# A change to a kernel

A Trainium2 kernel in raw Bass. Each change is traced through the code before it is run; then its result is given, and at the end why.

## The inputs

The reference program's inputs, by name, type and shape:

~~~text
x: float32 [16, 128, 512]
ctx_2048: float32 [16, 128, 512]
mask_BxS2_ik0: int32 [16, 128]
mask_Bx1xSxS2_ff0: float32 [16, 1, 128, 128]
mask_BxS2_bf1: bool [16, 128]
L0_xattn_q_w: float32 [512, 512]
L0_xattn_q_b: float32 [512]
L0_xattn_kv_w: float32 [512, 1024]
L0_xattn_kv_b: float32 [1024]
L0_xattn_out_w: float32 [512, 512]
L0_xattn_out_b: float32 [512]
L0_xattn_postnorm_w: float32 [512]
L0_xattn_mlp_w1: float32 [512, 2048]
L0_xattn_mlp_b1: float32 [2048]
L0_xattn_mlp_w2: float32 [2048, 512]
L0_xattn_mlp_b2: float32 [512]
L1_xattn_Wq: float32 [512, 512]
L1_xattn_bq: float32 [512]
L1_xattn_Wk: float32 [512, 128]
L1_xattn_bk: float32 [128]
L1_xattn_Wv: float32 [512, 128]
L1_xattn_bv: float32 [128]
L1_xattn_Wo: float32 [512, 512]
L1_xattn_bo: float32 [512]
L1_xattn_gamma: float32 [512]
L1_xattn_beta: float32 [512]
L2_xattn_ln1_w: float32 [512]
L2_xattn_ln1_b: float32 [512]
L2_xattn_q_w: float32 [512, 512]
L2_xattn_q_b: float32 [512]
L2_xattn_k_w: float32 [512, 512]
L2_xattn_k_b: float32 [512]
L2_xattn_v_w: float32 [512, 512]
L2_xattn_v_b: float32 [512]
L2_xattn_cproj_w: float32 [512, 512]
L2_xattn_cproj_b: float32 [512]
L2_xattn_ln2_w: float32 [512]
L2_xattn_ln2_b: float32 [512]
L2_xattn_fc_w: float32 [512, 2048]
L2_xattn_fc_b: float32 [2048]
L2_xattn_proj_w: float32 [2048, 512]
L2_xattn_proj_b: float32 [512]
L3_xattn_q_w: float32 [512, 512]
L3_xattn_q_b: float32 [512]
L3_xattn_kv_w: float32 [512, 1024]
L3_xattn_kv_b: float32 [1024]
L3_xattn_out_w: float32 [512, 512]
L3_xattn_out_b: float32 [512]
L3_xattn_postnorm_w: float32 [512]
L3_xattn_mlp_w1: float32 [512, 2048]
L3_xattn_mlp_b1: float32 [2048]
L3_xattn_mlp_w2: float32 [2048, 512]
L3_xattn_mlp_b2: float32 [512]
~~~

## The kernel

This version passes the check below. Parts that the changes do not touch are left out, as marked.

~~~python
from contextlib import ExitStack
import numpy as np
import concourse.bass as bass
from concourse import mybir
ALU = mybir.AluOpType
ACT = mybir.ActivationFunctionType
AX = mybir.AxisListType
F32 = mybir.dt.float32
F32R = mybir.dt.float32r
BF16 = mybir.dt.bfloat16
I32 = mybir.dt.int32
U8 = mybir.dt.uint8
P = 128
B = 16
PAIRS = B // 2
D = 512
FB = D // P
HID = 4 * D
NBLK = HID // P
ROWB = 4
GROUPS = B // ROWB
MASKED = -1e30
KB = 256
LATENT, GQA, CROSS = "latent", "gqa", "cross"
class Layer:
    def __init__(self, n, kind, first_round, first_use, homes, probs, blocks):
        self.n, self.kind = n, kind
        self.b0, self.p0, self.r0, self.u0 = B * n, PAIRS * n, first_round, first_use
        self.per_pair = 2 if kind == CROSS else 4
        self.rounds = PAIRS * self.per_pair
        self.segs = 2 if kind == LATENT else 4
        self.seg = D // self.segs
        self.scale = {LATENT: 1.0 / 32, GQA: 0.25, CROSS: float(np.float32(1.0) / np.sqrt(32).astype(np.float32))}[kind]
        self.eps = 1e-5 if kind == CROSS else 1e-6
        self.homes, self.probs = homes, probs
        self.mlp = kind != GQA
        self.blocks = blocks
    def round(self, p, k):
        return self.r0 + p * self.per_pair + k
    def use(self, p, k):
        return self.u0 + p * self.per_pair + k
    def root(self, b, k=0):
        return {0: b, 1: B + 2 * b + k, 2: 3 * B + b, 3: 4 * B + b}[self.n]
class Mlp:
    def __init__(self, m, y, first_use):
        self.m, self.y, self.g0, self.u0 = m, y, GROUPS * m, first_use
def build(nc, ins, out):
    L = [Layer(0, LATENT, 0, 0, {"k": (0, 1), "v": (2, 3), "q": (4, 5), "o": (6, 7)}, 12,
# ... lines 49 to 54 left out
    M = {0: Mlp(0, L[0], 32), 2: Mlp(1, L[2], 84), 3: Mlp(2, L[3], 120)}
    ctx = ExitStack()
    with ctx:
        def sb(name, shape, dt):
            return ctx.enter_context(nc.sbuf_tensor(name, shape, dt))
        def sem(name):
            return ctx.enter_context(nc.semaphore(name))
        C_KB = 76
        with nc.sbuf_tensor("plain_low", [P, 8 * 2048], F32) as plain_low, \
                nc.sbuf_tensor("plain_high", [P, 8 * 2048], F32) as plain_high, \
                nc.sbuf_tensor("plain_work", [P, C_KB * KB], F32) as plain_work:
# ... lines 66 to 68 left out
        def shaped(v, shape):
            names = "abcd"[:len(shape)]
            if len(shape) == 1:
                return v
            return v.rearrange(f"p ({' '.join(names)}) -> p {' '.join(names)}", **dict(zip(names[1:], shape[1:])))
        def work(t, at_kb, *shape):
            at, n = int(at_kb * KB), int(np.prod(shape))
            return shaped(t[2][:, at:at + n], shape)
        def slots(t, s, *shape):
            at, n = (s % 8) * 2048, int(np.prod(shape))
            return shaped(t[s // 8][:, at:at + n], shape)
        W = [slots(rounded, s, 2048) for s in range(16)]
        XC = work(rounded, 0, 2, FB, 4 * P)
        KT_L = work(rounded, 16, 2, 4, 4 * P)
        KT_G = [work(rounded, 16 + 4 * h, 2, 2, 2 * P) for h in range(2)]
        KT_C = work(rounded, 16, 2, 4, 2 * P)
        QT = work(rounded, 48, 2, 4, 2 * P)
        V_L = [work(plain, 32 + 8 * h, 4, D) for h in range(2)]
        V_C = [work(plain, 32 + 4 * h, 2, D) for h in range(2)]
        V_G = [work(plain, 32 + 2 * h, 8, 2, 32) for h in range(2)]
        x_nat = work(plain, 56, 2, D)
        stage = work(plain, 56, FB, 4 * P)
        qk_mask = work(plain, 60, 2, 2, P)
        hidden = work(plain, 64, 2, D)
        wide_bias = work(plain, 68, D)
# ... lines 94 to 101 left out
        UT = work(rounded, 0, 2, FB, D)
        G = work(rounded, 16, 4, 2, D)
# ... lines 104 to 107 left out
        def prob(y):
            return [slots(plain, y.probs + h, 4, D) for h in range(2)]
        def prob_t(y):
            return work(plain, 36, 4, D) if y.kind == GQA else slots(plain, y.probs + 2, 4, D)
        def heads_t(y):
            return slots(rounded, 15 if y.kind == GQA else y.probs + 3, 2, 2, 4, P)
        ident = sb("ident", [P, P], F32)
        cols = sb("columns", [P, 4, 44], F32)
        ones_row = sb("ones_row", [P, P], BF16)
        neg_max = sb("neg_max", [P, 2, 4, 4], F32)
        row_sum = sb("row_sum", [P, 2, 4, 4], F32)
        inv_sum = sb("inv_sum", [P, 2, 4, 4], F32)
# ... lines 120 to 128 left out
        PS = ctx.enter_context(nc.psum_tensor("banks", [P, 8, D], F32))
        def rows(name):
            return nc.dram_tensor(name, [B, P, D], F32).ap()
# ... lines 132 to 136 left out
        ctx_split = nc.dram_tensor("ctx_split", [PAIRS, P, 2, FB, 2 * P], F32).ap()
        def group_of(t, g):
            return t[ROWB * g:ROWB * (g + 1)].rearrange("r p n -> p r n")
        filled = [sem(f"filled{i}") for i in range(4)]
        evac = [sem(f"evacuated{i}") for i in range(4)]
        s_filled = [sem(f"scores_filled{i}") for i in range(4)]
        s_free = [sem(f"scores_free{i}") for i in range(4)]
        hi_done = sem("hi_done")
        ident_zero, ones_zero, ident_done, consts, cols_loaded = sem("ident_zero"), sem("ones_zero"), sem("ident_done"), sem("consts"), sem("cols_loaded")
        maxed, exped, inverted, normed = sem("maxed"), sem("exped"), sem("inverted"), sem("normed")
        mask_loaded, mask_ready = sem("mask_loaded"), sem("mask_ready")
        qk_loaded = [sem(f"qk_mask_loaded{i}") for i in range(2)]
# ... lines 149 to 165 left out
        def wait(eng, s, value):
            if value > 0:
                eng.wait_ge(s, value)
        ring = {}
        def bank(key):
            return PS[:, 4 + ring[key] % 4, :]
        def begin(pe, key):
            n = len(ring)
            ring[key] = n
            wait(pe, evac[n % 4], n // 4)
            return PS[:, 4 + n % 4, :]
        def filled_by(key):
            return filled[ring[key] % 4]
        def evac_of(key):
            return evac[ring[key] % 4]
        def wait_filled(eng, key):
            eng.wait_ge(filled[ring[key] % 4], ring[key] // 4 + 1)
        def wait_evac(eng, key):
            eng.wait_ge(evac[ring[key] % 4], ring[key] // 4 + 1)
        hi_at = {}
        def hi_count(key):
            hi_at[key] = len(hi_at) + 1
            return 1
        def wait_hi(dve, key):
            dve.wait_ge(hi_done, hi_at[key])
        def col(y, i):
            return cols[:, y.n, i:i + 1]
        def of_round(y, k):
            return (k, 0) if y.kind == CROSS else (k % 2, k // 2)
        def stored_count(gb):
            return 16 * (gb // 2 + 1)
        def h_count(y, b):
            return 16 * ((B * (y.n - 1) + b) // 2 + 1)
        def c_index(y, p):
            return PAIRS * (y.n - 1) + p
        def mask_index(y, p):
            return PAIRS * {0: 0, 2: 1, 3: 2}[y.n] + p
        def aff_index(y, p, i):
            return 2 * p + i
        def v_last(y, p):
            return ("V", y.n, p, {LATENT: 3, GQA: 0, CROSS: 1}[y.kind])
        tile_table, first_tile, count = {}, {}, 0
        def attention_tiles(y):
# ... lines 209 to 214 left out
            for i, name in enumerate("qo" if y.kind == GQA else "kvqo"):
# ... lines 216 to 218 left out
                for f in range(FB):
                    t.append((a[i, f], D, W[hi][:, f * D:(f + 1) * D], W[lo][:, f * D:(f + 1) * D], y.scale if name == "q" else None))
            return t
        def mlp_tiles(y):
            t = []
            a = ins[f"mlp_w{y.n}"]
            for j in range(NBLK):
                s = y.blocks[j]
                t.append((a[j, 0], D, W[s][:, 0:D], W[s][:, D:2 * D], None))
                t.append((a[j, 1], D, W[s][:, 2 * D:3 * D], W[s][:, 3 * D:4 * D], None))
            return t
# ... lines 230 to 234 left out
        def load_tile(sp, key, i):
            n = first_tile[key] + i
            src, width = tile_table[key][i][:2]
            wait(sp, tile_split, n - 1)
            sp.dma_start(raw[:, n % 2, 0:width], src).then_inc(raw_loaded[n % 2], 16)
        def split_tile(pool, key, i):
            n = first_tile[key] + i
            src, width, hi, lo, scale = tile_table[key][i]
            buf = raw[:, n % 2, 0:width]
            pool.wait_ge(raw_loaded[n % 2], 16 * (n // 2 + 1))
            if scale is not None:
                pool.tensor_scalar(buf, buf, scale, 1.0, ALU.mult, ALU.mult).then_inc(raw_scaled, 1)
                pool.wait_ge(raw_scaled, scale_order.index((key, i)) + 1)
            pool.tensor_copy(hi, buf).then_inc(tile_hi, 1)
            pool.wait_ge(tile_hi, n + 1)
            pool.tensor_tensor(lo, buf, hi.bitcast(F32), ALU.subtract).then_inc(tile_split, 1)
        def tiles_ready(pe, key, i):
            pe.wait_ge(tile_split, first_tile[key] + i + 1)
        def three_passes(pe, dst, lhs, rhs, first, last):
            for n, (i, j) in enumerate(((1, 0), (0, 1), (0, 0))):
                mm = pe.matmul(dst, lhs(i), rhs(j), start=first and n == 0, stop=last and n == 2, skip_group_check=True)
            return mm
        def weight(y, name, h, f, lo, hi):
            if name in ("gk", "gv"):
                at = 1024 * h + 256 * f + (P if name == "gv" else 0)
                return W[10][:, at + lo:at + hi]
            return W[y.homes[name][h]][:, f * D + lo:f * D + hi]
        def pe_weights(pe, y, name):
            if y.n == 0 and name != "o":
                pe.wait_ge(head_ready, "kqv".index(name) + 1)
            elif y.kind == GQA:
                tiles_ready(pe, ("a", 1), {"kv": 3, "q": 7, "o": 11}[name])
            else:
                tiles_ready(pe, ("a", y.n), 3 if y.n == 0 else 4 * "kvqo".index(name) + 3)
        def pe_inputs(pe, y, p):
            if y.n == 0:
                pe.wait_ge(xc_ready, p + 1)
                return
            pe.wait_ge(c_loaded, 16 * (c_index(y, p) + 1))
            if y.kind == CROSS:
                pe.wait_ge(aff_split, 2 * p + 2)
            else:
                wait_evac(pe, ("X", y.n, p, 0))
                wait_evac(pe, ("X", y.n, p, 1))
        def pe_turn_x(pe, y, p):
            for i in range(2):
                dst = begin(pe, ("X", y.n, p, i))
                pe.wait_ge(x_loaded[i], 16 * (c_index(y, p) + 1))
                for f in range(FB):
                    mm = pe.transpose(dst[:, f * P:(f + 1) * P], x_nat[:, i, f * P:(f + 1) * P], ident[:, :])
                mm.then_inc(filled_by(("X", y.n, p, i)), 1)
# ... lines 286 to 306 left out
        def pe_queries(pe, y, p, i):
            if p == 0:
                pe_weights(pe, y, "q")
            key = ("Q", y.n, p, i)
            dst = begin(pe, key)
            for j in range(2):
                t = 2 * i + j
                for f in range(FB):
                    mm = three_passes(pe, dst[:, j * 256:j * 256 + 256], lambda h: weight(y, "q", h, f, t * P, t * P + P),
                                      lambda h: XC[:, h, f, 2 * P:4 * P], f == 0, f == FB - 1)
            mm.then_inc(filled_by(key), 1)
# ... lines 318 to 332 left out
        def pe_scores(pe, y, p, k):
            b, s = of_round(y, k)
            u = y.use(p, k)
            n_blk = 4 if y.kind == CROSS else 2
            if y.kind == GQA:
# ... lines 338 to 348 left out
            for i in range(n_blk):
                c = n_blk * s + i
                for r in range(4):
                    if i == 0:
                        wait(pe, s_free[r], u)
                    part = slice(32 * r, 32 * r + 32)
                    if y.kind == LATENT:
                        key_t = lambda h: KT_L[part, h, c, :].rearrange("p (x b n) -> p x b n", x=2, b=2)[:, :, b, :]
                    elif y.kind == GQA:
                        key_t = lambda h: KT_G[p % 2][part, h, :, b * P:(b + 1) * P]
                    else:
                        key_t = lambda h: KT_C[part, h, c, b * P:(b + 1) * P]
                    dst = PS[:, r, i * width:(i + 1) * width]
                    if y.kind != CROSS:
                        dst = dst.rearrange("p (x n) -> p x n", x=2)
                    mm = three_passes(pe, dst, lambda h: QT[part, h, c, b * P:(b + 1) * P], key_t, i == 0, y.kind == GQA and i == n_blk - 1)
                    if y.kind == GQA and i == n_blk - 1:
                        mm.then_inc(s_filled[r], 1)
            if y.kind != GQA:
                pe.wait_ge(mask_ready, mask_index(y, p) + 1)
                for r in range(4):
                    part = slice(32 * r, 32 * r + 32)
                    dst = PS[:, r, :].rearrange("p (i n) -> p i n", i=n_blk)[:, :, 0:P]
                    pe.matmul(dst, ones_row[part, :], mask_row[part, p % 2, b, :].unsqueeze(1).broadcast_to([32, n_blk, P]),
                              start=False, stop=True, skip_group_check=True).then_inc(s_filled[r], 1)
        def pe_turn_probs(pe, y, p, k):
            R = y.round(p, k)
            pr = prob(y)[R % 2]
            for r in range(4):
                key = ("T", R, r)
                dst = begin(pe, key)
                pe.wait_ge(normed, 4 * R + r + 1)
                for t in range(4):
                    mm = pe.transpose(dst[:, t * P:(t + 1) * P], pr[:, r, t * P:(t + 1) * P], ident[:, :])
                mm.then_inc(filled_by(key), 1)
        def pe_attend(pe, y, p, k):
            R = y.round(p, k)
# ... lines 386 to 423 left out
        def pe_turn_u(pe, m, g, f):
            key = ("u", m.g0 + g, f)
            dst = begin(pe, key)
            if f == 0:
                pe.wait_ge(u_loaded, 16 * (m.g0 + g + 1))
            for r in range(ROWB):
                mm = pe.transpose(dst[:, r * P:(r + 1) * P], u_nat[:, r, f * P:(f + 1) * P], ident[:, :])
            mm.then_inc(filled_by(key), 1)
# ... lines 432 to 486 left out
            pe_scores(pe, y, 0, 0)
            pe_queries(pe, y, 0, 1)
            pe_values(pe, y, 0, 0)
            for p in range(PAIRS):
                more = p + 1 < PAIRS
                pe_scores(pe, y, p, 1)
                pe_turn_probs(pe, y, p, 0)
                if more:
                    pe_turn_x(pe, y, p + 1)
                if p:
                    pe_out(pe, y, 2 * p - 1)
                pe_attend(pe, y, p, 0)
                if more:
                    pe_keys(pe, y, p + 1, 0)
                pe_scores(pe, y, p, 2)
                pe_turn_probs(pe, y, p, 1)
                if more:
                    pe_queries(pe, y, p + 1, 0)
                pe_attend(pe, y, p, 1)
                pe_scores(pe, y, p, 3)
                pe_turn_probs(pe, y, p, 2)
                if more:
                    pe_values(pe, y, p + 1, 0)
                pe_attend(pe, y, p, 2)
                if more:
                    pe_scores(pe, y, p + 1, 0)
                pe_turn_probs(pe, y, p, 3)
                pe_out(pe, y, 2 * p)
                pe_attend(pe, y, p, 3)
                if more:
                    pe_queries(pe, y, p + 1, 1)
            pe_out(pe, y, B - 1)
        def pe_cross(pe, y):
            pe_turn_x(pe, y, 0)
            for i in range(2):
                pe_keys(pe, y, 0, i)
            for i in range(2):
                pe_queries(pe, y, 0, i)
            pe_scores(pe, y, 0, 0)
            for i in range(2):
                pe_values(pe, y, 0, i)
            for p in range(PAIRS):
                more = p + 1 < PAIRS
                pe_scores(pe, y, p, 1)
                pe_turn_probs(pe, y, p, 0)
                if more:
                    pe_turn_x(pe, y, p + 1)
                pe_attend(pe, y, p, 0)
                if more:
                    for i in range(2):
                        pe_keys(pe, y, p + 1, i)
                    for i in range(2):
                        pe_queries(pe, y, p + 1, i)
                else:
                    for f in range(FB):
                        pe_turn_u(pe, M[y.n], 0, f)
                if p:
                    pe_out(pe, y, 2 * p - 1)
                if more:
                    pe_scores(pe, y, p + 1, 0)
                pe_turn_probs(pe, y, p, 1)
                pe_out(pe, y, 2 * p)
                pe_attend(pe, y, p, 1)
                if more:
                    for i in range(2):
                        pe_values(pe, y, p + 1, i)
            pe_out(pe, y, B - 1)
        def pe_mlp(pe, m):
            y = m.y
            def up(g, j):
                if j == 0:
                    for f in range(FB):
                        if y.kind == CROSS:
                            pe.wait_ge(aff_split, 2 * PAIRS + FB * g + f + 1)
                        else:
                            wait_evac(pe, ("u", m.g0 + g, f))
                if g == 0:
                    tiles_ready(pe, ("m", y.n), 2 * j)
                key = ("h", m.g0 + g, j)
                dst = begin(pe, key)
                home = W[y.blocks[j]]
                for f in range(FB):
                    mm = three_passes(pe, dst, lambda h: home[:, h * D + f * P:h * D + (f + 1) * P], lambda h: UT[:, h, f, :],
                                      f == 0, f == FB - 1)
                mm.then_inc(filled_by(key), 1)
            def down(g, j):
                if g == 0:
                    tiles_ready(pe, ("m", y.n), 2 * j + 1)
                pe.wait_ge(g_ready, (m.g0 + g) * NBLK + j + 1)
                home = W[y.blocks[j]]
                for r in range(ROWB):
                    if j == 0:
                        wait(pe, s_free[r], m.u0 + g)
                    mm = three_passes(pe, PS[:, r, :], lambda h: G[:, j % 4, h, r * P:(r + 1) * P],
                                      lambda h: home[:, (2 + h) * D:(3 + h) * D], j == 0, j == NBLK - 1)
                    if j == NBLK - 1:
                        mm.then_inc(s_filled[r], 1)
                if j < NBLK - 1:
                    mm.then_inc(down_done, 1)
            for g in range(GROUPS):
                for j in range(NBLK):
                    up(g, j)
                    if j >= 2:
                        down(g, j - 2)
                if g + 1 < GROUPS:
                    for f in range(FB):
                        pe_turn_u(pe, m, g + 1, f)
                elif y.n < 3:
                    pe_turn_x(pe, L[y.n + 1], 0)
                down(g, NBLK - 2)
                down(g, NBLK - 1)
        def act_copy(act, key, dst):
            wait_filled(act, key)
            act.activation(dst, bank(key), ACT.Copy).then_inc(evac_of(key), 1)
        def act_probs(act, y, p, k, r):
            R = y.round(p, k)
            act_copy(act, ("T", R, r), prob_t(y)[:, r, :])
        def act_exp(act, y, p, k, r):
            R = y.round(p, k)
            pr = prob(y)[R % 2]
            act.wait_ge(maxed, 4 * R + r + 1)
            for g in range(y.segs):
                part = slice(g * y.seg, (g + 1) * y.seg)
                src = pr[:, r, part] if y.kind == GQA else PS[:, r, part]
                last = act.activation(pr[:, r, part], src, ACT.Exp, bias=neg_max[:, R % 2, r, g:g + 1],
                                      accum_out=row_sum[:, R % 2, r, g:g + 1])
            last.then_inc(exped if y.kind == GQA else s_free[r], 1)
        def act_heads(act, y, p, k):
            R = y.round(p, k)
            b, s = of_round(y, k)
            key = ("O", R)
            ot = heads_t(y)
            n_blk = 4 if y.kind == CROSS else 2
            wait_filled(act, key)
            for i in range(n_blk):
                c = n_blk * s + i
                last = act.activation(ot[:, b, 0, c, :], bank(key)[:, i * P:(i + 1) * P], ACT.Identity, bias=col(y, 8 + c))
            last.then_inc(hi_done, hi_count(key))
        def act_keys(act, y, p, i):
            key = ("K", y.n, p, i)
            wait_filled(act, key)
            if y.kind == LATENT:
                act.activation(KT_L[:, 0, i, :], bank(key), ACT.Identity, bias=col(y, 4 + i)).then_inc(hi_done, hi_count(key))
            elif y.kind == GQA:
                act.activation(k_sum, bank(key)[:, 0:2 * P], ACT.Identity, bias=col(y, 4)).then_inc(k_summed, 1)
                act.wait_ge(k_summed, p + 1)
                act.activation(KT_G[p % 2][:, 0, 0, :], k_sum, ACT.Copy, scale=even[:, 0:1])
                act.activation(KT_G[p % 2][:, 0, 1, :], k_sum, ACT.Copy, scale=odd[:, 0:1]).then_inc(hi_done, hi_count(key))
            else:
                for j in range(2):
                    t = 2 * i + j
                    last = act.activation(KT_C[:, 0, t, :], bank(key)[:, j * 256:j * 256 + 256], ACT.Identity, bias=col(y, 4 + t))
                last.then_inc(hi_done, hi_count(key))
        def act_queries(act, y, p, i):
            key = ("Q", y.n, p, i)
            wait_filled(act, key)
            for j in range(2):
                t = 2 * i + j
                last = act.activation(QT[:, 0, t, :], bank(key)[:, j * 256:j * 256 + 256], ACT.Identity, bias=col(y, t))
            last.then_inc(hi_done, hi_count(key))
        def act_values(act, y, p, i):
            key = ("V", y.n, p, i)
            if y.kind == GQA:
                if p == 0:
                    act.wait_ge(v_zeroed, 1)
                wait_filled(act, key)
                src = bank(key)[:, 0:2 * P].rearrange("p (x e d) -> p x e d", e=2, d=16)
                act.activation(V_G[p % 2][:, :, 0, 0:16], src[:, :, 0, :], ACT.Copy)
                act.activation(V_G[p % 2][:, :, 1, 16:32], src[:, :, 1, :], ACT.Copy).then_inc(evac_of(key), 1)
            else:
                if y.n == 3 and p == 0:
                    act.wait_ge(m_stored, 64 * (M[2].g0 + GROUPS))
                act_copy(act, key, (V_L if y.kind == LATENT else V_C)[p % 2][:, i, :])
        def act_x(act, y, p, i):
            key = ("X", y.n, p, i)
            wait_filled(act, key)
            if y.kind == CROSS:
                wait(act, aff_split, 2 * p + i - 1)
                for f in range(FB):
                    last = act.activation(affine[:, i, f * P:(f + 1) * P], bank(key)[:, f * P:(f + 1) * P], ACT.Identity,
                                          bias=col(y, 24 + f), scale=col(y, 20 + f))
                last.then_inc(evac_of(key), 1)
            else:
                act.activation(XC[:, 0, :, 2 * P + i * P:2 * P + (i + 1) * P], bank(key).rearrange("p (f n) -> p f n", f=FB),
                               ACT.Copy).then_inc(hi_done, hi_count(key))
        def act_stage(act, p):
            act.wait_ge(stage_loaded, 16 * (p + 1))
            if p:
                wait_filled(act, ("V", 0, p - 1, 3))
                act.wait_ge(ctx_stored, 16 * p)
            for f in range(0, FB, 2):
                act.activation(XC[:, 0, f:f + 2, :], stage[:, f:f + 2, :], ACT.Copy).then_inc(xc_hi, 1)
        def act_turn_u(act, m, g, f):
            key, y = ("u", m.g0 + g, f), m.y
            wait_filled(act, key)
            if y.kind == CROSS:
                wait(act, aff_split, 2 * PAIRS + FB * g + f - 1)
                act.activation(affine[:, f % 2, :], bank(key), ACT.Identity, bias=col(y, 16 + f), scale=col(y, 12 + f)).then_inc(evac_of(key), 1)
            else:
                act.activation(UT[:, 0, f, :], bank(key), ACT.Copy, scale=col(y, 12 + f)).then_inc(hi_done, hi_count(key))
        def act_round(act, y, p, k, turned, between):
            if turned:
                act_probs(act, y, *turned, 0)
            if k is not None:
                act_exp(act, y, p, k, 0)
            if turned:
                act_probs(act, y, *turned, 2)
            if k is not None:
                act_exp(act, y, p, k, 1)
            between()
            if k is not None:
                act_exp(act, y, p, k, 2)
                act_exp(act, y, p, k, 3)
        def nothing():
            pass
        def act_latent(act, y):
            if y.n == 0:
                act.wait_ge(consts, N_CONSTS)
                act_stage(act, 0)
                for i, name in enumerate("kqv"):
                    act.wait_ge(head_loaded[name], 16)
                    act.activation(W[y.homes[name][0]], head_w[name], ACT.Copy, scale=y.scale if name == "q" else 1.0).then_inc(head_hi, 1)
            act_keys(act, y, 0, 0)
            act_keys(act, y, 0, 1)
            act_queries(act, y, 0, 0)
            act_round(act, y, 0, 0, None, nothing)
            act_keys(act, y, 0, 2)
            act_keys(act, y, 0, 3)
            act_queries(act, y, 0, 1)
            act_values(act, y, 0, 0)
            act_values(act, y, 0, 2)
            for p in range(PAIRS):
                more = p + 1 < PAIRS
                def inputs():
                    if more and y.n:
                        act_x(act, y, p + 1, 0)
                        act_x(act, y, p + 1, 1)
                    elif more:
                        act_stage(act, p + 1)
                act_round(act, y, p, 1, (p, 0), inputs)
                act_heads(act, y, p, 0)
                if more:
                    act_keys(act, y, p + 1, 0)
                    act_keys(act, y, p + 1, 1)
                act_round(act, y, p, 2, (p, 1), nothing)
                if more:
                    act_queries(act, y, p + 1, 0)
                else:
                    act_turn_u(act, M[y.n], 0, 0)
                    act_turn_u(act, M[y.n], 0, 1)
                act_heads(act, y, p, 1)
                if more:
                    act_values(act, y, p + 1, 0)
                act_round(act, y, p, 3, (p, 2), nothing)
                if more:
                    act_keys(act, y, p + 1, 2)
                else:
                    act_turn_u(act, M[y.n], 0, 2)
                    act_turn_u(act, M[y.n], 0, 3)
                act_heads(act, y, p, 2)
                if more:
                    act_keys(act, y, p + 1, 3)
                act_round(act, y, p + 1, 0 if more else None, (p, 3), nothing)
                act_heads(act, y, p, 3)
                if more:
                    act_queries(act, y, p + 1, 1)
                    act_values(act, y, p + 1, 2)
        def act_gqa(act, y):
            act_keys(act, y, 0, 0)
            act_queries(act, y, 0, 0)
            act_round(act, y, 0, 0, None, nothing)
            act_queries(act, y, 0, 1)
            act_values(act, y, 0, 0)
            act.wait_ge(m_stored, 64 * GROUPS)
            for p in range(PAIRS):
                more = p + 1 < PAIRS
                def inputs():
                    if more:
                        act_x(act, y, p + 1, 0)
                        act_x(act, y, p + 1, 1)
                act_round(act, y, p, 1, (p, 0), inputs)
                act_heads(act, y, p, 0)
                if more:
                    act_keys(act, y, p + 1, 0)
                act_round(act, y, p, 2, (p, 1), nothing)
                if more:
                    act_queries(act, y, p + 1, 0)
                act_heads(act, y, p, 1)
                act_round(act, y, p, 3, (p, 2), nothing)
                if more:
                    act_values(act, y, p + 1, 0)
                act_heads(act, y, p, 2)
                act_round(act, y, p + 1, 0 if more else None, (p, 3), nothing)
                act_heads(act, y, p, 3)
                if more:
                    act_queries(act, y, p + 1, 1)
        def act_cross(act, y):
            act_x(act, y, 0, 0)
            act_x(act, y, 0, 1)
            for i in range(2):
                act_keys(act, y, 0, i)
            for i in range(2):
                act_queries(act, y, 0, i)
            act_round(act, y, 0, 0, None, nothing)
            act_values(act, y, 0, 0)
            for p in range(PAIRS):
                more = p + 1 < PAIRS
                def inputs():
                    if more:
                        act_x(act, y, p + 1, 0)
                        act_x(act, y, p + 1, 1)
                act_round(act, y, p, 1, (p, 0), inputs)
                act_heads(act, y, p, 0)
                if more:
                    for i in range(2):
                        act_keys(act, y, p + 1, i)
                    for i in range(2):
                        act_queries(act, y, p + 1, i)
                else:
                    for f in range(FB):
                        act_turn_u(act, M[y.n], 0, f)
                act_round(act, y, p + 1, 0 if more else None, (p, 1), nothing)
                act_heads(act, y, p, 1)
                if more:
                    act_values(act, y, p + 1, 0)
        def act_mlp(act, m):
            y = m.y
            for g in range(GROUPS):
                for j in range(NBLK):
                    key = ("h", m.g0 + g, j)
                    wait_filled(act, key)
                    wait(act, g_ready, (m.g0 + g) * NBLK + j - 1)
                    act.activation(gelu[:, j % 2, :], bank(key), ACT.Gelu_apprx_tanh, bias=col(y, 28 + j)).then_inc(evac_of(key), 1)
                if g + 1 < GROUPS:
                    for f in range(FB):
                        act_turn_u(act, m, g + 1, f)
                elif y.n < 3:
                    act_x(act, L[y.n + 1], 0, 0)
                    act_x(act, L[y.n + 1], 0, 1)
        def dve_max(dve, y, p, k, r):
            R, u = y.round(p, k), y.use(p, k)
            dve.wait_ge(s_filled[r], u + 1)
            src = PS[:, r, :]
            if y.kind == GQA:
                pr = prob(y)[R % 2]
                b = of_round(y, k)[0]
                if k == 0 and r == 0:
                    dve.wait_ge(qk_loaded[p % 2], 16 * (p // 2 + 1))
                dve.tensor_tensor(pr[:, r, :].rearrange("p (u n) -> p u n", u=4), src.rearrange("p (u n) -> p u n", u=4),
                                  qk_mask[:, p % 2, b, :].unsqueeze(1).broadcast_to([P, 4, P]), ALU.add).then_inc(s_free[r], 1)
                dve.wait_ge(s_free[r], u + 1)
                src = pr[:, r, :]
            dve.tensor_reduce(neg_max[:, R % 2, r, 0:y.segs], src.rearrange("p (g n) -> p g n", g=y.segs), AX.X, ALU.max,
                              negate=True).then_inc(maxed, 1)
        def dve_copy(dve, key, dst):
            wait_filled(dve, key)
            dve.tensor_copy(dst, bank(key)).then_inc(evac_of(key), 1)
        def dve_probs(dve, y, p, k, r):
            dve_copy(dve, ("T", y.round(p, k), r), prob_t(y)[:, r, :])
        def dve_invert(dve, y, p, k):
            R, u = y.round(p, k), y.use(p, k)
            for half in range(2):
                for r in (2 * half, 2 * half + 1):
                    if y.kind == GQA:
                        dve.wait_ge(exped, 4 * (R - y.r0) + r + 1)
                    else:
                        dve.wait_ge(s_free[r], u + 1)
                dve.reciprocal(inv_sum[:, R % 2, 2 * half:2 * half + 2, 0:y.segs],
                               row_sum[:, R % 2, 2 * half:2 * half + 2, 0:y.segs]).then_inc(inverted, 1)
        def dve_round(dve, y, p, k, turned, between):
            if k is not None:
                dve_max(dve, y, p, k, 0)
                dve_max(dve, y, p, k, 1)
            if turned:
                dve_probs(dve, y, *turned, 1)
            if k is not None:
                dve_max(dve, y, p, k, 2)
                dve_max(dve, y, p, k, 3)
            if turned:
                dve_probs(dve, y, *turned, 3)
            between()
            if k is not None:
                dve_invert(dve, y, p, k)
        def dve_heads(dve, y, p, k):
            R = y.round(p, k)
            b, s = of_round(y, k)
            key = ("O", R)
            ot = heads_t(y)
            n_blk = 4 if y.kind == CROSS else 2
            wait_hi(dve, key)
            for i in range(n_blk):
                c = n_blk * s + i
                last = dve.scalar_tensor_tensor(out=ot[:, b, 1, c, :], in0=bank(key)[:, i * P:(i + 1) * P], scalar=col(y, 8 + c),
                                                in1=ot[:, b, 0, c, :].bitcast(F32), op0=ALU.add, op1=ALU.subtract)
            last.then_inc(evac_of(key), 1)
        def dve_keys(dve, y, p, i):
            key = ("K", y.n, p, i)
            wait_hi(dve, key)
            if y.kind == LATENT:
                dve.scalar_tensor_tensor(out=KT_L[:, 1, i, :], in0=bank(key), scalar=col(y, 4 + i), in1=KT_L[:, 0, i, :].bitcast(F32),
                                         op0=ALU.add, op1=ALU.subtract).then_inc(evac_of(key), 1)
            elif y.kind == GQA:
                for e, keep in enumerate((even, odd)):
                    last = dve.scalar_tensor_tensor(out=KT_G[p % 2][:, 1, e, :], in0=k_sum, scalar=keep[:, 0:1],
                                                    in1=KT_G[p % 2][:, 0, e, :].bitcast(F32), op0=ALU.mult, op1=ALU.subtract)
                last.then_inc(evac_of(key), 1)
            else:
                for j in range(2):
                    t = 2 * i + j
                    last = dve.scalar_tensor_tensor(out=KT_C[:, 1, t, :], in0=bank(key)[:, j * 256:j * 256 + 256], scalar=col(y, 4 + t),
                                                    in1=KT_C[:, 0, t, :].bitcast(F32), op0=ALU.add, op1=ALU.subtract)
                last.then_inc(evac_of(key), 1)
        def dve_queries(dve, y, p, i):
            key = ("Q", y.n, p, i)
            wait_hi(dve, key)
            for j in range(2):
                t = 2 * i + j
                last = dve.scalar_tensor_tensor(out=QT[:, 1, t, :], in0=bank(key)[:, j * 256:j * 256 + 256], scalar=col(y, t),
                                                in1=QT[:, 0, t, :].bitcast(F32), op0=ALU.add, op1=ALU.subtract)
            last.then_inc(evac_of(key), 1)
        def dve_values(dve, y, p, i):
            if y.n == 3 and p == 0:
                dve.wait_ge(m_stored, 64 * (M[2].g0 + GROUPS))
            dve_copy(dve, ("V", y.n, p, i), (V_L if y.kind == LATENT else V_C)[p % 2][:, i, :])
        def dve_x(dve, y, p, i):
            key = ("X", y.n, p, i)
            at = 2 * P + i * P
            if y.kind == CROSS:
                wait_evac(dve, key)
                four = affine[:, i, :].rearrange("p (f n) -> p f n", f=FB)
                dve.tensor_copy(XC[:, 0, :, at:at + P], four).then_inc(aff_hi, 1)
                dve.wait_ge(aff_hi, 2 * p + i + 1)
                dve.tensor_tensor(XC[:, 1, :, at:at + P], four, XC[:, 0, :, at:at + P].bitcast(F32), ALU.subtract).then_inc(aff_split, 1)
            else:
                wait_hi(dve, key)
                dve.tensor_tensor(XC[:, 1, :, at:at + P], bank(key).rearrange("p (f n) -> p f n", f=FB),
                                  XC[:, 0, :, at:at + P].bitcast(F32), ALU.subtract).then_inc(evac_of(key), 1)
        def dve_stage(dve, p):
            for f in range(0, FB, 2):
                dve.wait_ge(xc_hi, 2 * p + f // 2 + 1)
                last = dve.tensor_tensor(XC[:, 1, f:f + 2, :], stage[:, f:f + 2, :], XC[:, 0, f:f + 2, :].bitcast(F32), ALU.subtract)
            last.then_inc(xc_ready, 1)
        def dve_turn_u(dve, m, g, f):
            key, y = ("u", m.g0 + g, f), m.y
            if y.kind == CROSS:
                k = 2 * PAIRS + FB * g + f
                wait_evac(dve, key)
                dve.tensor_copy(UT[:, 0, f, :], affine[:, f % 2, :]).then_inc(aff_hi, 1)
                dve.wait_ge(aff_hi, k + 1)
                dve.tensor_tensor(UT[:, 1, f, :], affine[:, f % 2, :], UT[:, 0, f, :].bitcast(F32), ALU.subtract).then_inc(aff_split, 1)
            else:
                wait_hi(dve, key)
                dve.scalar_tensor_tensor(out=UT[:, 1, f, :], in0=bank(key), scalar=col(y, 12 + f), in1=UT[:, 0, f, :].bitcast(F32),
                                         op0=ALU.mult, op1=ALU.subtract).then_inc(evac_of(key), 1)
        def dve_mask(dve, y, p):
            m = mask_index(y, p)
            dve.wait_ge(mask_loaded, 16 * (m + 1))
            src = mask_u8 if y.kind == CROSS else mask_i32
            dve.tensor_scalar(mask_row[:, p % 2].rearrange("p b n -> p (b n)"), src, 0.0, MASKED, ALU.is_equal, ALU.mult).then_inc(mask_ready, 1)
        def dve_moments(dve, y, b, k=0):
            rt = y.root(b, k)
            i = rt % 2
            wait(dve, rooted, rt - 1)
            dve.bn_stats(stats[:, i, :], hidden[:, b % 2, :]).then_inc(bn_done, 1)
            dve.wait_ge(bn_done, rt + 1)
            dve.bn_aggr(moments[:, i, :], stats[:, i, :]).then_inc(aggr_done, 1)
            dve.wait_ge(aggr_done, rt + 1)
            if y.kind == LATENT:
                dve.scalar_tensor_tensor(out=spread[:, i:i + 1], in0=moments[:, i, 0:1], scalar=moments[:, i, 0:1], in1=moments[:, i, 1:2],
                                         op0=ALU.mult, op1=ALU.add).then_inc(moments_ready, 1)
            else:
                dve.tensor_scalar(neg_mean[:, i:i + 1], moments[:, i, 0:1], -1.0, None, ALU.mult)
                dve.tensor_copy(spread[:, i:i + 1], moments[:, i, 1:2]).then_inc(moments_ready, 1)
        def dve_out(dve, y, b):
            key = ("out", y.n, b)
            wait_filled(dve, key)
            dve.wait_ge(biased, y.b0 + b + 1)
            dve.tensor_tensor(hidden[:, b % 2, :], bank(key), hidden[:, b % 2, :], ALU.add).then_inc(evac_of(key), 1)
            wait_evac(dve, key)
            dve_moments(dve, y, b)
        def dve_again(dve, y, b):
            dve.wait_ge(norm_ready, b + 1)
            dve_moments(dve, y, b, 1)
        def dve_latent(dve, y):
            if y.n == 0:
                dve_stage(dve, 0)
                for i, name in enumerate("kqv"):
                    hi, lo = y.homes[name]
                    dve.wait_ge(head_hi, i + 1)
                    dve.scalar_tensor_tensor(out=W[lo], in0=head_w[name], scalar=y.scale if name == "q" else 1.0, in1=W[hi].bitcast(F32),
                                             op0=ALU.mult, op1=ALU.subtract).then_inc(head_ready, 1)
            dve_mask(dve, y, 0)
# ... lines 979 to 988 left out
                def inputs():
                    if more and y.n:
                        dve_x(dve, y, p + 1, 0)
                        dve_x(dve, y, p + 1, 1)
                    elif more:
                        dve_stage(dve, p + 1)
# ... lines 995 to 1034 left out
                def inputs():
                    if more:
                        dve_x(dve, y, p + 1, 0)
                        dve_x(dve, y, p + 1, 1)
# ... lines 1039 to 1073 left out
                def inputs():
                    if more:
                        dve_x(dve, y, p + 1, 0)
                        dve_x(dve, y, p + 1, 1)
# ... lines 1078 to 1094 left out
        def dve_mlp(dve, m):
            y = m.y
            for g in range(GROUPS):
# ... lines 1098 to 1119 left out
                for r in range(ROWB):
                    dve.wait_ge(s_filled[r], m.u0 + g + 1)
                    dve.tensor_tensor(res[:, r, :], PS[:, r, :], res[:, r, :], ALU.add).then_inc(s_free[r], 1)
        def pool_norm(pool, y, p, k):
            R = y.round(p, k)
            pr = prob(y)[R % 2]
            for r in range(4):
                if r % 2 == 0:
                    pool.wait_ge(inverted, 2 * R + r // 2 + 1)
                for g in range(y.segs):
                    part = pr[:, r, g * y.seg:(g + 1) * y.seg]
                    last = pool.tensor_scalar(part, part, inv_sum[:, R % 2, r, g:g + 1], 1.0, ALU.mult, ALU.mult)
                last.then_inc(normed, 1)
        def pool_bias(pool, y, b):
            if b == 0:
                pool.wait_ge(bias_loaded, 16 * ({0: 0, 1: 2, 2: 3, 3: 5}[y.n] + 1))
            pool.wait_ge(hidden_loaded[b % 2], stored_count(y.b0 + b))
            h = hidden[:, b % 2, :]
            pool.tensor_tensor(h, h, wide_bias, ALU.add).then_inc(biased, 1)
        def pool_rstd(pool, rt, eps):
            i = rt % 2
            pool.wait_ge(moments_ready, rt + 1)
            pool.tensor_scalar(spread_eps[:, i:i + 1], spread[:, i:i + 1], eps, 1.0, ALU.add, ALU.mult).then_inc(eps_done, 1)
            pool.wait_ge(eps_done, rt + 1)
            pool.tensor_tensor(rstd[:, i:i + 1], spread_eps[:, i:i + 1], minus_half[:, :], ALU.pow).then_inc(rstd_done, 1)
            pool.wait_ge(rstd_done, rt + 1)
        def pool_root(pool, y, b):
# ... lines 1147 to 1154 left out
            pool.wait_ge(u_stored[b % 2], stored_count(y.b0 + b - 2))
            pool.tensor_scalar(u, h, neg_mean[:, i:i + 1], rstd[:, i:i + 1], ALU.add, ALU.mult).then_inc(rooted, 1)
            if y.kind == GQA:
                if b == 0:
# ... lines 1159 to 1161 left out
                pool.wait_ge(scaled, b + 1)
                pool.tensor_tensor(h, u, beta, ALU.add).then_inc(norm_ready, 1)
        def pool_again(pool, y, b):
            rt = y.root(b, 1)
            i = rt % 2
            pool_rstd(pool, rt, L[2].eps)
            pool.tensor_scalar(unit_g[:, b % 2, :], hidden[:, b % 2, :], neg_mean[:, i:i + 1], rstd[:, i:i + 1],
                               ALU.add, ALU.mult).then_inc(rooted, 1)
        def pool_mlp_tiles(pool, y, lo, hi):
            for i in range(lo, hi):
                if i == 8:
                    wait_filled(pool, v_last(y, PAIRS - 1))
                if i == 20:
                    wait_filled(pool, ("T", y.round(PAIRS - 1, y.per_pair - 1), 3))
                if i == 24:
                    wait_filled(pool, ("O", y.round(PAIRS - 1, y.per_pair - 1)))
                if i == 26:
                    wait_filled(pool, ("out", y.n, B - 1))
                split_tile(pool, ("m", y.n), i)
# ... lines 1181 to 1252 left out
        def pool_mlp(pool, m):
            y = m.y
            pool.wait_ge(bias_loaded, 16 * ({0: 1, 2: 4, 3: 6}[y.n] + 1))
            for g in range(GROUPS):
                gg = m.g0 + g
                pool.wait_ge(res_loaded, 16 * (gg + 1))
                for r in range(ROWB):
                    last = pool.tensor_tensor(res[:, r, :], res[:, r, :], wide_bias, ALU.add)
                last.then_inc(res_biased, 1)
            base = (m.g0 + GROUPS - 1) * (NBLK - 1)
            if y.n == 0:
# ... lines 1264 to 1274 left out
        def sp_mask(sp, y, p):
            m = mask_index(y, p)
            wait(sp, mask_ready, m)
            src, dst = (ins["mask_BxS2_bf1"], mask_u8) if y.kind == CROSS else (ins["mask_BxS2_ik0"], mask_i32)
            sp.dma_start(dst[0:P:32, :], src[2 * p:2 * p + 2].rearrange("b n -> (b n)").unsqueeze(0).broadcast_to([4, 2 * P])).then_inc(mask_loaded, 16)
        def sp_qk_mask(sp, p):
            sp.dma_start(qk_mask[:, p % 2], ins["mask_Bx1xSxS2_ff0"][2 * p:2 * p + 2].rearrange("b o q k -> (o q) b k")).then_inc(qk_loaded[p % 2], 16)
        def sp_x(sp, y, p):
            for i in range(2):
                sp.dma_start(x_nat[:, i, :], q_of[y.n][2 * p + i]).then_inc(x_loaded[i], 16)
        def sp_c(sp, y, p):
            sp.dma_start(XC[:, :, :, 0:2 * P].bitcast(F32), ctx_split[p]).then_inc(c_loaded, 16)
        def sp_stage(sp, p):
            sp.dma_start(stage, ins["inputs_t"][p]).then_inc(stage_loaded, 16)
        def sp_hidden(sp, y, b):
            sp.dma_start(hidden[:, b % 2, :], x_of[y.n][b]).then_inc(hidden_loaded[b % 2], 16)
        def sp_wide(sp, name):
            sp.dma_start(wide_bias, ins[name].rearrange("(a n) -> a n", a=1).broadcast_to([P, D])).then_inc(bias_loaded, 16)
        def sp_store_u(sp, y, b):
            if y.kind == LATENT:
                sp.wait_ge(rooted, y.root(b) + 1)
                sp.dma_start(u_of[y.n][b], hidden[:, b % 2, :]).then_inc(u_stored[b % 2], 16)
            elif y.kind == GQA:
                sp.wait_ge(rooted, y.root(b, 1) + 1)
                sp.dma_start(u_of[y.n][b], unit_g[:, b % 2, :]).then_inc(u_stored[b % 2], 16)
            else:
                sp.wait_ge(rooted, y.root(b) + 1)
                sp.dma_start(u_of[y.n][b], unit_c[:, b % 2, :]).then_inc(u_stored[b % 2], 16)
        def sp_store_h(sp, y, b):
            if y.kind == GQA:
                sp.wait_ge(norm_ready, b + 1)
                sp.dma_start(x_of[2][b], hidden[:, b % 2, :]).then_inc(h_stored[b % 2], 16)
            else:
                sp.wait_ge(rooted, y.root(b) + 1)
                sp.dma_start(r_of[2][b], hidden[:, b % 2, :]).then_inc(h_stored[b % 2], 16)
        def sp_next_hidden(sp, y, b):
            if y.kind != LATENT:
                sp.wait_ge(h_stored[b % 2], h_count(y, b - 2))
            if y.kind == GQA:
                sp.wait_ge(rooted, y.root(b - 2, 1) + 1)
            if y.kind == LATENT:
                sp.wait_ge(u_stored[b % 2], stored_count(y.b0 + b - 2))
            sp_hidden(sp, y, b)
        def sp_first_rows(sp, y):
            m = M[y.n]
            if y.n == 0:
                sp.wait_ge(xc_ready, PAIRS)
            else:
                wait_filled(sp, ("X", y.n, PAIRS - 1, 1))
            sp.wait_ge(u_stored[0], stored_count(y.b0 + 2))
            sp.wait_ge(u_stored[1], stored_count(y.b0 + 3))
            sp.dma_start(u_nat, group_of(u_of[y.n], 0)).then_inc(u_loaded, 16)
        def sp_first_res(sp, y):
            wait_filled(sp, ("O", y.round(PAIRS - 1, 1) if y.kind == CROSS else y.round(PAIRS - 2, 3)))
            if y.kind == CROSS:
                sp.wait_ge(h_stored[0], h_count(y, 2))
                sp.wait_ge(h_stored[1], h_count(y, 3))
            sp.dma_start(res, group_of(r_of[y.n], 0)).then_inc(res_loaded, 16)
# ... lines 1333 to 1372 left out
        def sp_gqa(sp, y):
            sp.wait_ge(s_filled[3], M[0].u0 + GROUPS)
            for t, name in ((gamma, "gamma"), (beta, "beta")):
                sp.dma_start(t, ins[f"L1_xattn_{name}"].rearrange("(a n) -> a n", a=1).broadcast_to([P, D])).then_inc(gb_loaded, 16)
            for p in range(PAIRS):
                more, far = p + 1 < PAIRS, p + 2 < PAIRS
                if more:
                    wait_filled(sp, v_last(y, p))
                    sp_c(sp, y, p + 1)
                    if p:
                        sp.wait_ge(s_free[3], y.use(p - 1, 3) + 1)
                    sp_qk_mask(sp, p + 1)
                load_tile(sp, ("a", 2), 2 * p)
# ... lines 1386 to 1397 left out
        def sp_gqa_tail(sp, y):
            for b in (B - 2, B - 1):
                sp_store_h(sp, y, b)
                sp_store_u(sp, y, b)
# ... lines 1402 to 1459 left out
        def sp_mlp(sp, m):
            y = m.y
            def next_rows(g):
                wait_filled(sp, ("u", m.g0 + g - 1, FB - 1))
                for b in (ROWB * g + 2, ROWB * g + 3):
                    sp.wait_ge(u_stored[b % 2], stored_count(y.b0 + b))
                sp.dma_start(u_nat, group_of(u_of[y.n], g)).then_inc(u_loaded, 16)
            def next_res(g):
                sp.wait_ge(m_stored, 64 * (m.g0 + g))
                sp.dma_start(res, group_of(r_of[y.n], g)).then_inc(res_loaded, 16)
            def store(g):
                for r in range(ROWB):
                    sp.wait_ge(s_free[r], m.u0 + g + 1)
                    sp.dma_start(y_of[y.n][ROWB * g + r], res[:, r, :]).then_inc(m_stored, 16)
            def before_next(z):
# ... lines 1475 to 1507 left out
        N_CONSTS = 4 + 2 + 2 + 1
        block = ctx.enter_context(nc.Block())
        @block.tensor
        def _(pe):
            pe.wait_ge(consts, N_CONSTS)
            pe_latent(pe, L[0])
            pe_mlp(pe, M[0])
            pe_gqa(pe, L[1])
            pe_cross(pe, L[2])
            pe_mlp(pe, M[2])
            pe_latent(pe, L[3])
            pe_mlp(pe, M[3])
        @block.scalar
        def _(act):
            act_latent(act, L[0])
            act_mlp(act, M[0])
            act_gqa(act, L[1])
            act_cross(act, L[2])
            act_mlp(act, M[2])
            act_latent(act, L[3])
            act_mlp(act, M[3])
        @block.vector
        def _(dve):
# ... lines 1531 to 1533 left out
            for r in range(4):
                last = dve.memset(ones_row[32 * r:32 * r + 1, :], 1.0)
            last.then_inc(consts, 1)
            dve.wait_ge(cols_loaded, 16)
            for y in L:
                dve.tensor_scalar(cols[:, y.n, 0:4], cols[:, y.n, 0:4], y.scale, None, ALU.mult).then_inc(consts, 1)
            dve.wait_ge(ident_done, 1)
            groups = ident[:, :].rearrange("p (g two d) -> p g two d", two=2, d=16)
            dve.tensor_reduce(even[:, :], groups[:, :, 0, :], AX.XY, ALU.add).then_inc(consts, 1)
            dve.tensor_reduce(odd[:, :], groups[:, :, 1, :], AX.XY, ALU.add).then_inc(consts, 1)
            dve.wait_ge(consts, N_CONSTS)
            dve_latent(dve, L[0])
# ... lines 1546 to 1597 left out
def laid_out(inputs):
# ... lines 1599 to 1605 left out
    def put(n, at, v):
        v = v.reshape(-1, P).T
        columns[:, n, at:at + v.shape[1]] = v
    def blocks(w):
        return w.reshape(FB, P, -1)
    def grouped(w):
        return np.ascontiguousarray(w.reshape(-1, 8, 4, 16).transpose(0, 2, 1, 3)).reshape(-1, D)
    for n in (0, 1, 2, 3):
        p = f"L{n}_xattn_"
        if n == 1:
# ... lines 1616 to 1619 left out
            put(n, 8, np.tile(a[p + "bv"], 4))
# ... lines 1621 to 1643 left out
def kernel(**inputs):
    import concourse.bacc as _bacc
    from concourse.bass_utils import run_bass_kernel_spmd as _run
    nc = _bacc.Bacc("TRN2", target_bir_lowering=False, num_devices=1)
    arrays = laid_out(inputs)
    ins = {n: nc.dram_tensor(n, a.shape, mybir.dt.from_np(a.dtype), kind="ExternalInput").ap() for n, a in arrays.items()}
    out = nc.dram_tensor("out", (B, P, D), F32, kind="ExternalOutput").ap()
    build(nc, ins, out)
    r = _run(nc, [arrays], core_ids=[0])
    return r.results[0]["out"]
~~~

## The check

Each version is built for the chip and then run in the instruction-level simulator with its race detector on. The run must end, and the outputs must be finite and agree with the reference within bounds. A version can fail by a data race, a semaphore race, a deadlock, NaN or inf, wrong values, a read of memory that it has not written, or a refusal by the build. The simulator fills memory that was never written with NaN and refuses most reads of bytes that still belong to an earlier tile. The race detector takes semaphore waits and drains, with what follows from them, as order. Queue order serves between TensorE's matmuls and transposes, except in the row-tile case below; on another engine it does not order a compute instruction's write after an earlier compute instruction's read, whatever the distance. It also counts as data races, when nothing orders them, two engines on one PSUM bank and 32-partition quadrant, reads included; two matmuls from different row tiles of one tiling mode into one bank and quadrant; and two Pool instructions in which different Q7 cores both read or both write the same 16 partitions, the cores being counted from each operand's start partition. A wait on an engine's compute instruction covers its earlier compute instructions. Most reads of SBUF or PSUM bytes last written under another tensor's name are refused, padding included.

## Change 1, to the kernel above

~~~diff
--- before.py
+++ after.py
@@ -607,8 +607,9 @@
             act.wait_ge(maxed, 4 * R + r + 1)
             for g in range(y.segs):
                 part = slice(g * y.seg, (g + 1) * y.seg)
-                src = pr[:, r, part] if y.kind == GQA else PS[:, r, part]
-                last = act.activation(pr[:, r, part], src, ACT.Exp, bias=neg_max[:, R % 2, r, g:g + 1],
+                gqa = y.kind == GQA
+                last = act.activation(pr[:, r, part], pr[:, r, part] if gqa else PS[:, r, part], ACT.Exp, scale=-1.0 if gqa else 1.0,
+                                      bias=neg_max[:, R % 2, r, g:g + 1],
                                       accum_out=row_sum[:, R % 2, r, g:g + 1])
             last.then_inc(exped if y.kind == GQA else s_free[r], 1)
         def act_heads(act, y, p, k):
@@ -832,10 +833,12 @@
                 b = of_round(y, k)[0]
                 if k == 0 and r == 0:
                     dve.wait_ge(qk_loaded[p % 2], 16 * (p // 2 + 1))
-                dve.tensor_tensor(pr[:, r, :].rearrange("p (u n) -> p u n", u=4), src.rearrange("p (u n) -> p u n", u=4),
-                                  qk_mask[:, p % 2, b, :].unsqueeze(1).broadcast_to([P, 4, P]), ALU.add).then_inc(s_free[r], 1)
-                dve.wait_ge(s_free[r], u + 1)
-                src = pr[:, r, :]
+                for g in range(4):
+                    part = slice(g * P, (g + 1) * P)
+                    last = dve.tensor_tensor_reduce(pr[:, r, part], src[:, part], qk_mask[:, p % 2, b, :], -1.0, 3.0e38, ALU.add, ALU.min,
+                                                    accum_out=neg_max[:, R % 2, r, g:g + 1])
+                last.then_inc(maxed, 1)
+                return
             dve.tensor_reduce(neg_max[:, R % 2, r, 0:y.segs], src.rearrange("p (g n) -> p g n", g=y.segs), AX.X, ALU.max,
                               negate=True).then_inc(maxed, 1)
         def dve_copy(dve, key, dst):
~~~

### Trace

1. Hunks in diff order.
 - Hunk 1, `act_exp`: in the grouped-query (GQA) layer the Exp gets `scale=-1.0`; other layers get `scale=1.0`. Source choice (`pr` for GQA, `PS[:, r, part]` otherwise), bias `neg_max`, `accum_out=row_sum` and the increment target `exped if y.kind == GQA else s_free[r]` stay.
 - Hunk 2, `dve_max`, GQA branch: one `tensor_tensor` add over 512 columns with `.then_inc(s_free[r], 1)`, the wait `dve.wait_ge(s_free[r], u + 1)` and `src = pr[:, r, :]` go. Four `tensor_tensor_reduce` calls over 128 columns come in, writing `pr[:, r, part]` and `neg_max[:, R % 2, r, g:g + 1]`; the last increments `maxed`, then `return` skips the shared `tensor_reduce`.

2. Hunk 1, arithmetic. Does the negated source agree with the negated scale? The Trainium skill's ScalarE page gives `func(scale * in + bias)`. If the new vector instruction stores -(score + mask) in `pr` and the minimum of that in `neg_max`, then Exp computes exp((score + mask) - max). The minimum of the negated values is the negated maximum, which is the sign the old `negate=True` gave. With 3.0e38 as the start of the minimum, any real value replaces it. The sign convention is coherent if the -1.0 argument scales the sum. For other layers `scale=1.0` alters nothing.

3. Hunk 2, operands. `src` is `PS[:, r, :]`, so `src[:, part]` is [128, 128] fp32 in PSUM bank r. `qk_mask[:, p % 2, b, :]` is [128, 128] in SBUF. That is one PSUM tensor input on VectorE, which is allowed, and both outputs are fp32 in SBUF. The segments match: `segs` is 4 for GQA and `seg` is 128, as in `g * P`. The builder's exact signature for this instruction is not printed; nothing visible makes the call illegal.

4. Does ACT see complete data? `act.wait_ge(maxed, 4 * R + r + 1)` follows the last of four DVE instructions, and a wait on an engine's compute instruction covers its earlier compute instructions. Count of `maxed`: still one per (R, r), through the branch for GQA and through the `tensor_reduce` otherwise. For the first GQA round, R = 32 (8 pairs × 4 rounds of layer 0), r = 0: ACT waits for 129, and 128 came from layer 0. That count holds. The removed wait guarded the read of `pr` by the reduce on the same engine; the reduce is gone too, so no same-engine read-after-write remains there.

5. Slot reuse of `neg_max`. Could the write for R overtake ACT's read for R - 2? `dve_invert` in GQA waits `exped`, which ACT's Exp increments, so when those inverts stand in the DVE stream the read of an older round is covered before a later write. The stream order in `dve_gqa` is partly left out. `dve_round` shows the invert after the four maxima of each round, which suffices from round to round.

6. The removed increment. Who now increments `s_free[r]` in the GQA layer? Printed increments of `s_free`: `act_exp`, only when the kind is not GQA; the removed line in `dve_max`; and `dve_mlp`, `.then_inc(s_free[r], 1)`. In the GQA layer ACT increments `exped` instead. So no printed line gives a GQA increment now.

7. Could a left-out line supply it? Old accounting: the DVE waited `s_free[r] >= u + 1` straight after its own increment, and the use numbers fill exactly. Layer 0 has uses 0 to 31, `Mlp(0, L[0], 32)` has 32 to 35, GQA then has 8 × 4 = 32 uses, 36 to 67, layer 2 has 8 × 2 = 16, 68 to 83, and `Mlp(1, L[2], 84)` starts at 84. That is one increment per use, and for GQA the removed line was it. A hidden second increment in the same uses would have let PE through early in the passing version, before the DVE had read the bank. The diff adds none.

8. PE by hand, first trips. Layer 0 gives 32 increments per r from ACT, and the MLP's four groups give 4, so `s_free[r]` = 36.
 - `pe_scores(pe, y, 0, 0)`: `u = y.use(0, 0)` = 36; `wait(pe, s_free[r], u)` passes at 36. The matmuls fill banks 0 to 3 and increment `s_filled[r]` to 37.
 - DVE: `dve.wait_ge(s_filled[r], u + 1)` is 37 and passes. Four reduces run, `maxed` rises, and `s_free[r]` remains 36.
 - ACT: Exp runs on `pr`, and `exped` rises. `s_free[r]` remains 36.
 - The next scores call is `pe_scores(pe, y, p, 1)` with p = 0: u = 37, and `wait(pe, s_free[0], 37)` at i = 0, r = 0. The value is 36.
 Lines 338 to 348 inside `pe_scores` are left out, but the loop after them handles GQA explicitly (`elif y.kind == GQA` in `key_t`), so the wait at `if i == 0` is reached.

9. Can anything raise it while PE sits there? The next writers of `s_free` after GQA are ACT's Exp in the cross layer and `dve_mlp` of the second MLP. Both need `s_filled` or scores from PE, directly or through `maxed`. PE executes its queue in order and cannot pass the wait. The DVE waits for `s_filled[0] >= 38`, and ACT for `maxed` of round 33. Pool and SP may run on a little, but neither has a printed increment of `s_free`. So the wait is never met.

10. Other consumers of the lost count. `sp_gqa` has `sp.wait_ge(s_free[3], y.use(p - 1, 3) + 1)`; at p = 1 that is 40, also unreachable. The cross layer's `wait(pe, s_free[r], u)` from 68 would fail as well. These come after the block of step 8.

11. A race before the stall? The bank reads by the DVE in round 32 follow `s_filled`, and PE does not write those banks again because it is blocked. The old write of `pr` by the DVE and the new one touch the same bytes at the same place in the stream. Nothing earlier is altered in behaviour, as layer 0 and its MLP never take the GQA branch.

12. Weighing. The sign change looks coherent, and the `maxed` count balances. The certain fault is the lost `s_free[r]` increment: PE should stop at the second GQA score round, waiting for 37 with the semaphore at 36, on every schedule. The lesser risk is a builder refusal of the new call, for which no printed line speaks. The forecast is a deadlock.

Verdict before the run: it deadlocks (chance of passing: 2 in 100).

### Result

The version deadlocked.

~~~text
DeadlockException: Deadlock detected!
simulate(): machine quiescent with 77 timeline(s) still parked — deadlock:
  core 0 I-21657: parked on SemWait { wait: SyncWait { sync_type: semaphore, id: 102, ant_name: Some("filled2"), wait_mode: sem_ge_imm, wait_value: Some(86), wait_reg: None }, receive_overhead_ns: 8 }
  core 0 I-26018: parked on SemWait { wait: SyncWait { sync_type: semaphore, id: 108, ant_name: Some("scores_filled0"), wait_mode: sem_ge_imm, wait_value: Some(38), wait_reg: None }, receive_overhead_ns: 7 }
[cut]
~~~

## Trying a fix

Step 8 found this: `scores_filled0` parked at 38 is DVE's next GQA wait, because PE stays at 37 on `s_free[0]`, which holds 36. The printed message does not name the owner of `filled2` at 86. The first GQA Exp, behind `maxed`, can supply the missing increment.

~~~diff
--- before.py
+++ after.py
@@ -612,4 +612,6 @@
                                       bias=neg_max[:, R % 2, r, g:g + 1],
                                       accum_out=row_sum[:, R % 2, r, g:g + 1])
+                if gqa and g == 0:
+                    last.then_inc(s_free[r], 1)
             last.then_inc(exped if y.kind == GQA else s_free[r], 1)
         def act_heads(act, y, p, k):
~~~

Each GQA use again adds one to `s_free[r]`, so the counts run from 36 to 68. ACT increments after its `maxed` wait, which covers all four DVE reads of the bank and mask. `exped` stays on the last Exp. PE now also depends on ACT's progress, as in the latent layer, and the printed orders agree. The main remaining risk is a hidden fault in the fused instruction: its argument order, the sign, or its accumulator. Chance of passing: 82 in 100.

The patched version passed the check.

The pass confirms that GQA lacked one `s_free[r]` increment per use, and the later waits on that count, `sp_gqa`'s too, are met. The fault is cured and the fused reduce and negated Exp stay, but PE's next write to bank `r` now also waits for ACT's first Exp, which reads `pr` and not the bank; that overlap is given up. The patched version was not run on a chip.

## Why change 1 failed

The deciding rule comes from the code: each use of a score bank needs one increment of `s_free[r]`, since `pe_scores` waits for `u` of them before it writes the bank again. Before the change, the increment on the GQA `tensor_tensor` gave it. A chip would hang as well; the Trainium skill's page on debugging hangs names unsatisfiable semaphore waits as a cause. Not run there.

The trace in hindsight. The forecast was right. Steps 6 to 8 decided it.

Step 9 is false in "ACT for `maxed` of round 33". After round 32, `act_round` for `k` = 1 first calls `act_probs`, so ACT stops in `wait_filled` on `("T", 32, 0)`. The ring takes 256 entries for layer 0, 80 for the MLP, then two X, K, two Q and V, so this is likely entry 342 = 4·85 + 2, which is `filled[2]` at 86.

Step 3 left the builder's signature open and step 2 rested on the -1.0 scaling the sum. The failing version was built and ran, and the patched version keeps both lines and passes, so those doubts are settled for the check. Step 8 named the left-out lines of `pe_scores` and relied on the loop after them; the result agrees.

To carry over. When a fused instruction replaces one that released a buffer, list each semaphore the old one incremented, find who still waits on it, and check that every use still gets its increment.
